# A change to a kernel

A Trainium2 kernel in raw Bass. Each change is traced through the code before it is run; then its result is given, and at the end why.

## The inputs

The reference program's inputs, by name, type and shape:

~~~text
L0_attn_x: float32 [4, 2048, 512]
L0_attn_W_in: float32 [2048, 512]
L0_attn_conv_w: float32 [1024, 1, 4]
L0_attn_conv_b: float32 [1024]
L0_attn_W_B: float32 [64, 1024]
L0_attn_W_C: float32 [1024, 64]
L0_attn_D_param: float32 [1024]
L0_attn_W_out: float32 [512, 1024]
L0_attn_ln_gamma: float32 [512]
L0_attn_ln_beta: float32 [512]
L0_ffn_gate_w: float32 [8, 512]
L0_ffn_ln_gamma: float32 [512]
L0_ffn_ln_beta: float32 [512]
L0_ffn_fc1s: float32 [8, 2048, 512]
L0_ffn_b1s: float32 [8, 2048]
L0_ffn_fc2s: float32 [8, 512, 2048]
L0_ffn_b2s: float32 [8, 512]
~~~

## The kernel

This version passes the check below. Parts that the changes do not touch are left out, as marked.

~~~python
from contextlib import ExitStack
import concourse.bass as bass
from concourse import mybir
from concourse.alu_op_type import AluOpType as ALU
F32 = mybir.dt.float32
F32R = mybir.dt.float32r
BF16 = mybir.dt.bfloat16
U32 = mybir.dt.uint32
ACT = mybir.ActivationFunctionType
AX = mybir.AxisListType
RADD = bass.bass_isa.ReduceOp.add
P = 128
N, D, C, S, E, F = 8192, 512, 1024, 64, 8, 2048
SEQ = 2048
TB = 512
NB = N // TB
BPS = SEQ // TB
J = TB // P
NT = N // P
KD = D // P
NC_ = C // P
NW = 2 * NC_
FT = F // P
CAP = N // E
XW = D + E
EPS = 1e-5
DECAY, INPUT_FACTOR = 0.95, 0.05
LO = 32
HI = CAP // LO
GATE_GAP = 808
EXPERT_GAP = 240
class Counts:
    def __init__(self, nc, stack):
        self.nc, self.stack, self.counts = nc, stack, []
    def count(self, name, start=1):
        c = self.stack.enter_context(self.nc.semaphore(name))
        self.counts.append((c, start))
        return c
    def tick(self, name):
        return self.stack.enter_context(self.nc.semaphore(name))
    def start(self, sp):
        for c, start in self.counts:
            sp.sem_inc(c, start)
class Mem:
    def __init__(self, nc, stack, counts):
        self.nc, self.stack, self.counts = nc, stack, counts
        self.count, self.tick = counts.count, counts.tick
        self.ends_at = {}
    def sb(self, name, shape, dt=F32):
        tile = self.stack.enter_context(self.nc.sbuf_tensor(name, shape, dt))
        self.ends_at[name] = self.nc.sbuf_base
        return tile
    def over(self, name, end, size, shape, dt=F32):
        return self.nc.alloc_sbuf_tensor_at(name, shape, dt, offset=end - size)
def f(ap):
    return ap.bitcast(F32)
class RowEnds:
# ... lines 58 to 92 left out
    def load_x(self, sp, b, j, first_turn=False):
        if not first_turn:
            sp.wait_ge(self.c_fin, (b - 1) * J + j + 1 + 1)
        sp.dma_start(self.x_rows[j][:, :], self.x[b, j]).then_inc(self.c_xt[j], 16)
    def store(self, sp, b, j):
        sp.wait_ge(self.c_fin, b * J + j + 1 + 1)
        sp.dma_start(self.out[b, j], self.res[j][:, :]).then_inc(self.c_st[j], 16)
# ... lines 100 to 118 left out
    def add_beta(self, pool, b, j):
        pool.wait_ge(self.c_s, b * J + j + 1 + 1)
        pool.tensor_tensor(self.x_rows[j][:, :], self.x_rows[j][:, :], self.beta[:, :],
                           ALU.add).then_inc(self.c_sb, 1)
# ... lines 123 to 138 left out
        dve.wait_ge(self.c_po, n + 1 + 1)
        dve.wait_ge(self.c_mv, b * J + 1)
        dve.bn_stats(self.stats[:, j, :], self.res[j][:, :]).then_inc(self.c_bn, 1)
        dve.wait_ge(self.c_bn, n + 1 + 1)
        dve.wait_ge(self.c_rs, b + 1)
        dve.wait_ge(self.c_fin, b * J + 1)
        dve.sem_inc(self.d_tick, 1)
        dve.bn_aggr(self.mv[:, j, :], self.stats[:, j, :]).then_inc(self.c_mv, 1)
    def scale(self, dve, b, j):
        n = b * J + j
        dve.wait_ge(self.c_mv, (b + 1) * J + 1)
        dve.wait_ge(self.c_g, n + 1)
        dve.scalar_tensor_tensor(out=self.res[j][:, :], in0=self.res[j][:, :], scalar=self.mv[:, j, 0:1],
                                 in1=self.gamma[:, :], op0=ALU.subtract, op1=ALU.mult).then_inc(self.c_g, 1)
    def finish(self, dve, b, j):
        n = b * J + j
        dve.wait_ge(self.c_g, n + 1 + 1)
        dve.wait_ge(self.c_rs, b + 1 + 1)
        dve.wait_ge(self.c_sb, n + 1 + 1)
        dve.scalar_tensor_tensor(out=self.res[j][:, :], in0=self.res[j][:, :], scalar=self.rstd[:, j:j + 1],
                                 in1=self.x_rows[j][:, :], op0=ALU.mult, op1=ALU.add).then_inc(self.c_fin, 1)
class Between:
    def __init__(self, m):
        self.c_in_low = m.count("g_wl")
        self.c_gate_rows = m.count("g_gd")
        self.c_xt_store = [m.count(f"g_xs{i}") for i in range(4)]
        self.c_row_end = m.count("g_nb")
        self.c_gate_t = m.count("g_t")
        self.c_scores = m.count("g_se")
        self.c_small_in = m.count("g_win")
        self.c_small_low = m.count("g_sl")
        self.c_tanh = m.count("g_ta")
        self.c_gates = m.count("g_v")
        self.c_th = m.count("m_th")
        self.c_tl = m.count("m_tl")
        self.c_t = m.count("m_t")
        self.c_cv = m.count("m_cv")
        self.c_ho = m.count("m_ho")
        self.c_list_out = m.count("l_out")
class MixerWeights:
    def __init__(self, m):
        self.wb = m.sb("wb", [P, NC_, 2 * S], F32R)
        self.wc_hh = m.sb("wc_hh", [P, C], F32R)
        self.wc_lh = m.sb("wc_lh", [P, C], F32R)
        self.cw = m.sb("cw", [P, NC_, 4])
        self.cb = m.sb("cb", [P, NC_])
        self.dp = m.sb("dp", [P, NC_])
def stage_gate(mem, t, gates, ident, w, ends, ew, banks, sums):
    R = 4
    NG = NB // R
    m = mem
    xt = [m.sb(f"g_x{i}", [P, J, D]) for i in range(R)]
    xnt = [m.sb(f"g_xnt{i}", [P, KD, TB]) for i in range(R)]
    m.sb("g_gap", [P, GATE_GAP])
    gv = m.sb("g_gv", [P, J, E])
    stats = m.sb("g_stats", [P, J, 6])
    mv = [m.sb(f"g_mv{i}", [P, J, 2]) for i in range(2)]
    std = m.sb("g_std", [P, J])
    rstd = [m.sb(f"g_rstd{i}", [P, J]) for i in range(2)]
    shift = [m.sb(f"g_shift{i}", [P, J]) for i in range(2)]
    half = m.sb("g_half", [P, J])
    sc_t = m.sb("g_sc_t", [E, TB])
    tanh = m.sb("g_tanh", [P, J * E])
    gw = m.sb("g_gw", [P, KD, E])
    staged2 = m.over("g_staged2", ends.xn_end, J * D * 4, [P, 4, TB])
    pt = banks[0:KD]
    pst = banks[6][0:E, :]
    psc = banks[7][:, 0:J * E]
    w_raw = ends.res
    w_h, w_l = ew.w1, ew.w2
    c_id = m.count("g_id")
    c_gw = m.count("g_gw_in")
    c_x = [m.count(f"g_x_in{i}") for i in range(R)]
    c_raw = ends.c_raw
    c_wh = m.count("g_wh")
    c_wl = sums.c_in_low
    c_gd = sums.c_gate_rows
    c_xs = sums.c_xt_store
    c_bn = m.count("g_bn")
    c_mv = m.count("g_mv_set")
    c_eps = m.count("g_eps")
    c_rs = m.count("g_rs")
    c_nb = sums.c_row_end
    c_xn = m.count("g_xn")
    c_t = sums.c_gate_t
    c_tc = m.count("g_tc")
    c_th, c_tl = sums.c_th, sums.c_tl
    c_se = sums.c_scores
    c_sr = m.count("g_sr")
    c_sc = m.count("g_sc")
    c_win = sums.c_small_in
    c_sh = m.count("g_sh")
    c_sl = sums.c_small_low
    c_ta = sums.c_tanh
    c_v = sums.c_gates
    p_tick, d_tick = ends.p_tick, ends.d_tick
    t_tick = m.tick("g_ttick")
    x_v = t["x"].rearrange("(b j p) d -> b p j d", p=P, j=J)
    gd_v = t["gate_rows"].rearrange("(b j p) e -> b p j e", p=P, j=J)
    xs_v = t["xt_rows"].rearrange("b p (k n) -> b p k n", k=KD)
    def at(b):
        return 0 if type(b) is int and b == NB - 1 else b + 1
    def store(sp, b):
        sp.wait_ge(c_v, b * 2 + 1 + 1)
        sp.dma_start(gd_v[at(b)], gv[:, :, :]).then_inc(c_gd, 16)
    def gate_values(dve, b):
        dve.wait_ge(c_ta, b + 1 + 1)
        dve.wait_ge(c_gd, 16 * b + 1)
        half_tanh = tanh[:, :].rearrange("p (j e) -> p j e", e=E)
        dve.tensor_scalar(gv[:, :, :], half_tanh, 1.0, 0.5, ALU.add, ALU.mult).then_inc(c_v, 1)
        dve.tensor_scalar(gates[:, :, bass.ds(at(b) * J, J)], tanh[:, :].rearrange("p (j e) -> p e j", e=E),
                          1.0, 0.5, ALU.add, ALU.mult).then_inc(c_v, 1)
    def turn_scores(pe, b):
        pe.wait_ge(c_sr, b + 1 + 1)
        pe.wait_ge(c_ta, b + 1)
        pe.sem_inc(t_tick, 1)
        for j in range(J):
            last = pe.transpose(psc[:, j * E:(j + 1) * E], sc_t[:, j * P:(j + 1) * P],
                                ident[0:E, 0:E])
        last.then_inc(c_sc, 1)
    def turn_tanh(act, b):
        act.wait_ge(c_sc, b + 1 + 1)
        act.wait_ge(c_v, b * 2 + 1)
        act.activation(tanh[:, :], psc, ACT.Tanh).then_inc(c_ta, 1)
    def end_store(sp):
        store(sp, NB - 1)
    def end_values(dve):
        gate_values(dve, NB - 1)
    def end_scores(pe):
        turn_scores(pe, NB - 1)
    def end_tanh(act):
        turn_tanh(act, NB - 1)
    def sync(sp):
        def load_raw(b, i, first=False):
            if not first:
                sp.wait_ge(c_wl, b - R + 1 + 1)
            sp.dma_start(w_raw[i][:, :], t["w_in"][:, bass.ds(b, 1), :].rearrange("p o d -> p (o d)")
                         ).then_inc(c_raw[i], 16)
        def load_x(b, i):
            sp.dma_start(xt[i][:, :, :], x_v[at(b)]).then_inc(c_x[i], 16)
        def store_xt(b, i):
            sp.wait_ge(c_tc, (b + 1) * KD + 1)
            sp.dma_start(xs_v[at(b)], xnt[i][:, :, :]).then_inc(c_xs[i], 16)
        def group(h, first=False, last=False):
            for i in range(R):
                b = h * R + i
                sp.wait_ge(c_t, (b + 1) * KD + 1)
                load_x(NB - R + i if last else b + R, i)
                if not (first and i == 0):
                    store(sp, b - 1)
                store_xt(b, i)
                load_raw(NB - R + i if last else b + R, i)
        load_x(0, 0)
        sp.dma_start(gw[:, :, :], t["gate_w"]).then_inc(c_gw, 16)
        load_x(1, 1)
        m.counts.start(sp)
        for i in range(2, R):
            load_x(i, i)
        for i in range(R):
            load_raw(i, i, True)
        group(0, first=True)
        with sp.Fori(1, NG - 2) as h:
            group(h)
        sp.dma_start(staged2[0:S, 0:2, :], t["w_c"]).then_inc(c_win, 16)
        sp.dma_start(staged2[S:P, 0:2, :], t["w_c"]).then_inc(c_win, 16)
        sp.dma_start(staged2[:, 2, :], t["w_b"]).then_inc(c_win, 16)
        group(NG - 2, last=True)
        sp.dma_start(w.cw[:, :, :], t["conv_w"]).then_inc(c_win, 16)
        sp.dma_start(w.cb[:, :], t["conv_b"]).then_inc(c_win, 16)
        sp.dma_start(w.dp[:, :], t["d_param"]).then_inc(c_win, 16)
        sp.dma_start(ends.gamma[:, :], t["ln_g"].to_broadcast([P, D])).then_inc(c_win, 16)
        sp.dma_start(ends.beta[:, :], t["ln_b"].to_broadcast([P, D])).then_inc(c_win, 16)
        for i in range(R):
            store(sp, NB - R + i - 1)
            if i < R - 1:
                store_xt(NB - R + i, i)
    def gpsimd(pool):
        pool.wait_ge(c_id, 0 + 1)
        pool.memset(ident[:, :], 0.0).then_inc(c_id, 1)
        pool.memset(half[:, :], -0.5).then_inc(c_id, 1)
        pool.wait_ge(c_id, 2 + 1)
        pool.affine_select(out=ident[:, :], in_=ident[:, :], compare_op=ALU.not_equal, fill=1.0,
                           base=0, pattern=[[-1, P]], channel_multiplier=1).then_inc(c_id, 1)
        def turn(b, i):
            here = bass.ds(at(b) * J, J)
            pool.wait_ge(c_mv, (b + 1) * J + 1)
            pool.wait_ge(c_rs, b + 1)
            if type(b) is not int or b >= 2:
                pool.wait_ge(c_xn, (b - 1) * J + 1)
            pool.sem_inc(p_tick, 1)
            pool.tensor_scalar(std[:, :], mv[i % 2][:, :, 1], EPS, None, ALU.add).then_inc(c_eps, 1)
            pool.wait_ge(c_eps, b + 1 + 1)
            pool.tensor_tensor(rstd[i % 2][:, :], std[:, :], half[:, :], ALU.pow).then_inc(c_rs, 1)
            pool.wait_ge(c_rs, b + 1 + 1)
            pool.tensor_tensor(shift[i % 2][:, :], mv[i % 2][:, :, 0], rstd[i % 2][:, :],
                               ALU.mult).then_inc(c_nb, 1)
            pool.wait_ge(c_nb, 4 * b + 1 + 1)
            pool.sem_inc(p_tick, 1)
            pool.tensor_scalar(shift[i % 2][:, :], shift[i % 2][:, :], -1.0, None, ALU.mult).then_inc(c_nb, 1)
            pool.wait_ge(c_nb, 4 * b + 2 + 1)
            pool.sem_inc(p_tick, 1)
            pool.tensor_copy(ends.row_scale[:, here], rstd[i % 2][:, :]).then_inc(c_nb, 1)
            pool.tensor_copy(ends.row_shift[:, here], shift[i % 2][:, :]).then_inc(c_nb, 1)
        def w_low(b, i):
            tile = bass.ds(b, 1)
            pool.wait_ge(c_wh, b + 1 + 1)
            pool.sem_inc(p_tick, 1)
            pool.tensor_tensor(w_l[:, tile, :].rearrange("p o d -> p (o d)"), w_raw[i][:, :],
                               f(w_h[:, tile, :]).rearrange("p o d -> p (o d)"),
                               ALU.subtract).then_inc(c_wl, 1)
        for i in range(R):
            turn(i, i)
            w_low(i, i)
        with pool.Fori(1, NG - 1) as h:
            for i in range(R):
                turn(h * R + i, i)
                w_low(h * R + i, i)
        for i in range(R):
            turn(NB - R + i, i)
            w_low(NB - R + i, i)
        pool.wait_ge(c_sh, 2 + 1)
        pool.tensor_tensor(w.wc_lh[0:S, :], staged2[0:S, 0:2, :].rearrange("p a b -> p (a b)"),
                           f(w.wc_hh[0:S, :]), ALU.subtract).then_inc(c_sl, 1)
        pool.wait_ge(c_sh, 3 + 1)
        pool.tensor_tensor(w.wb[:, :, S:2 * S], staged2[:, 3, :].rearrange("p (c s) -> p c s", s=S),
                           f(w.wb[:, :, 0:S]), ALU.subtract).then_inc(c_sl, 1)
    def vector(dve):
        def statistics(b, h, i):
            dve.wait_ge(c_x[i], h * 16 + 16 + 1)
            dve.wait_ge(c_mv, b * J + 1)
            for j in range(J):
                dve.bn_stats(stats[:, j, :], xt[i][:, j, :]).then_inc(c_bn, 1)
            dve.wait_ge(c_bn, (b + 1) * J + 1)
            if type(b) is not int or b >= 2:
                dve.wait_ge(c_nb, (b - 1) * 4 + 1)
                dve.wait_ge(c_xn, (b - 1) * J + 1)
            dve.sem_inc(d_tick, 1)
            for j in range(J):
                dve.bn_aggr(mv[i % 2][:, j, :], stats[:, j, :]).then_inc(c_mv, 1)
        def normalise(b, i):
            dve.wait_ge(c_rs, b + 1 + 1)
            for j in range(J):
                dve.tensor_scalar(xt[i][:, j, :], xt[i][:, j, :], mv[i % 2][:, j, 0:1],
                                  rstd[i % 2][:, j:j + 1], ALU.subtract, ALU.mult).then_inc(c_xn, 1)
        def group(h, first=False, last=False):
            for i in range(R):
                b = h * R + i
                normalise(b, i)
                if first and i == 0:
                    statistics(1, 0, 1)
                if not (last and i >= R - 2):
                    statistics(b + 2, h + 1 if i >= R - 2 else h, (i + 2) % R)
                if not (first and i == 0):
                    gate_values(dve, b - 1)
        statistics(0, 0, 0)
        group(0, first=True)
        with dve.Fori(1, NG - 1) as h:
            group(h)
        dve.wait_ge(c_win, 48 + 1)
        dve.tensor_scalar(staged2[:, 3, :], staged2[:, 2, :], INPUT_FACTOR, None,
                          ALU.mult).then_inc(c_id, 1)
        group(NG - 1, last=True)
        for k in range(KD):
            dve.wait_ge(c_th, k + 1 + 1)
            dve.tensor_tensor(ew.yt_l[0][:, k, :], pt[k][:, :], f(ew.yt_h[0][:, k, :]),
                              ALU.subtract).then_inc(c_tl, 1)
    def tensor(pe):
        def group(h, first=False):
            for i in range(R):
                b = h * R + i
                pe.wait_ge(c_xn, (b + 1) * J + 1)
                for k in range(KD):
                    pe.wait_ge(c_tc, ((b - 1) * KD + k + 1 if not (first and i == 0) else 0) + 1)
                    for j in range(J):
                        last = pe.transpose(pt[k][:, j * P:(j + 1) * P],
                                            xt[i][:, j, k * P:(k + 1) * P], ident[:, :])
                    last.then_inc(c_t, 1)
                if not (first and i == 0):
                    turn_scores(pe, b - 1)
                pe.wait_ge(c_sr, b + 1)
                for k in range(KD):
                    pe.wait_ge(c_tc, b * KD + k + 1 + 1)
                    pe.matmul(pst, gw[:, k, :], xnt[i][:, k, :], start=(k == 0),
                              stop=(k == KD - 1)).then_inc(c_se, 1)
        pe.wait_ge(c_id, 3 + 1)
        pe.wait_ge(c_gw, 16 + 1)
        group(0, first=True)
        with pe.Fori(1, NG) as h:
            group(h)
    def scalar(act):
        def w_high(b, h, i):
            act.wait_ge(c_raw[i], h * 16 + 16 + 1)
            tile = bass.ds(b, 1)
            act.copy(w_h[:, tile, :].rearrange("p o d -> p (o d)"), w_raw[i][:, :]).then_inc(c_wh, 1)
        def group(h, first=False, last=False):
            for i in range(R):
                b = h * R + i
                if last and i == R - 1:
                    w_high(b, h, i)
                if not first:
                    act.wait_ge(c_xs[i], h * 16 + 1)
                for k in range(KD):
                    act.wait_ge(c_t, b * KD + k + 1 + 1)
                    act.copy(xnt[i][:, k, :], pt[k][:, :]).then_inc(c_tc, 1)
                    if last and i == R - 1:
                        act.copy(ew.yt_h[0][:, k, :], pt[k][:, :]).then_inc(c_th, 1)
                if not (first and i == 0):
                    turn_tanh(act, b - 1)
                if not (last and i == R - 1):
                    w_high(b, h, i)
                act.wait_ge(c_se, (b + 1) * KD + 1)
                act.wait_ge(c_sc, b + 1)
                act.copy(sc_t[:, :], pst).then_inc(c_sr, 1)
        group(0, first=True)
        with act.Fori(1, NG - 1) as h:
            group(h)
        act.wait_ge(c_win, 48 + 1)
        act.copy(w.wc_hh[:, :], staged2[:, 0:2, :].rearrange("p a b -> p (a b)")).then_inc(c_sh, 1)
        act.copy(w.wc_lh[S:P, :], staged2[S:P, 0:2, :].rearrange("p a b -> p (a b)")).then_inc(c_sh, 1)
        act.wait_ge(c_id, 4 + 1)
        act.copy(w.wb[:, :, 0:S], staged2[:, 3, :].rearrange("p (c s) -> p c s", s=S)).then_inc(c_sh, 1)
        group(NG - 1, last=True)
    return sync, gpsimd, vector, tensor, scalar, end_store, end_values, end_scores, end_tanh
class Experts:
    def __init__(self, m, t, ends):
        self.t = t
        self.w1 = m.sb("w_h", [P, NW, D], F32R)
        self.w2 = m.sb("w_l", [P, NW, D], F32R)
        self.w1r = m.over("w1r", m.ends_at["w_h"], FT * D * 4, [P, FT, D])
        self.w2r = m.over("w2r", m.ends_at["w_l"], FT * D * 4, [P, FT, D])
        self.yt_h = [m.sb("xt_h", [P, KD, TB], F32R)]
        self.yt_l = [m.sb("xt_l", [P, KD, TB], F32R)]
        self.rows = m.sb("rows", [P, J, XW])
        self.gamma = m.sb("f_ln_g", [P, D])
        self.beta = m.sb("f_ln_b", [P, D])
        self.idx = m.sb("idx", [P, (2 * E + 1) * J], U32)
        self.idx_c = [m.sb(f"idx_c{i}", [P, J], U32) for i in range(2)]
        self.kept = [m.sb(f"kept{i}", [P, J, E]) for i in range(2)]
        self.stats = m.sb("f_stats", [P, J, 6])
        self.mv = m.sb("f_mv", [P, J, 2])
        self.std = m.sb("f_std", [P, J])
        self.rstd = m.sb("f_rstd", [P, J])
        self.c_w = [m.count(f"f_w{i}") for i in range(FT)]
        self.c_small = m.count("f_small")
        self.c_idx = m.count("f_idx")
        self.c_ga = [m.tick(f"f_ga{j}") for j in range(J)]
        self.c_sc = [m.tick(f"f_sc{j}") for j in range(J)]
        self.c_ix = m.count("f_ix")
        self.c_kp = m.count("f_kp")
        self.c_bn = m.count("f_bn")
        self.c_mv = m.count("f_mv")
        self.c_eps = m.count("f_eps")
        self.c_rs = m.count("f_rs")
        self.c_g = m.count("f_g")
        self.c_nm = m.count("f_nm")
        self.p_tick, self.d_tick = ends.p_tick, ends.d_tick
    def load(self, sp, e, i):
        sp.dma_start(self.w1r[:, i, :], self.t["fc1"][e, i]).then_inc(self.c_w[i], 16)
        sp.dma_start(self.w2r[:, i, :], self.t["fc2"][e, i]).then_inc(self.c_w[i], 16)
    def take_list(self, pool, g, i):
        pool.wait_ge(self.c_idx, 16 + 1)
        pool.sem_inc(self.p_tick, 1)
        pool.tensor_copy(self.idx_c[i][:, :], self.idx[:, bass.ds(g * J, J)]).then_inc(self.c_ix, 1)
    def gather(self, pool, g, j, i=0):
        pool.wait_ge(self.c_ix, g + 1 + 1)
        pool.wait_ge(self.c_kp, g + 1)
        pool.sem_inc(self.p_tick, 1)
        pool.indirect_dma_start(
            out=self.rows[:, j, 0:D], out_offset=None, in_=self.t["x"][:, :],
            in_offset=bass.IndirectOffsetOnAxis(ap=self.idx_c[i][:, j:j + 1], axis=0),
        ).then_inc(self.c_ga[j], 16)
    def gather_gates(self, pool, g, j, i=0):
        pool.wait_ge(self.c_mv, (g + 1) * J + 1)
        pool.sem_inc(self.p_tick, 1)
        pool.indirect_dma_start(
            out=self.rows[:, j, D:XW], out_offset=None, in_=self.t["gate_rows"][:, :],
            in_offset=bass.IndirectOffsetOnAxis(ap=self.idx_c[i][:, j:j + 1], axis=0),
        ).then_inc(self.c_ga[j], 16)
    def inverse_std(self, pool, g, half):
        for j in range(J):
            n = g * J + j
            pool.wait_ge(self.c_mv, n + 1 + 1)
            pool.wait_ge(self.c_rs, n + 1)
            pool.sem_inc(self.p_tick, 1)
            pool.tensor_scalar(self.std[:, j:j + 1], self.mv[:, j, 1:2], 1.0 + EPS, EPS * EPS, ALU.mult,
                               ALU.add).then_inc(self.c_eps, 1)
            pool.wait_ge(self.c_eps, n + 1 + 1)
            pool.tensor_tensor(self.rstd[:, j:j + 1], self.std[:, j:j + 1], half[:, 0:1],
                               ALU.pow).then_inc(self.c_rs, 1)
    def statistics(self, dve, g, j):
        n = g * J + j
        dve.wait_ge(self.c_ga[j], 32 * g + 16)
        dve.wait_ge(self.c_mv, n + 1)
        dve.bn_stats(self.stats[:, j, :], self.rows[:, j, 0:D]).then_inc(self.c_bn, 1)
        dve.wait_ge(self.c_bn, n + 1 + 1)
        dve.wait_ge(self.c_nm, g * J + 1)
        dve.sem_inc(self.d_tick, 1)
        dve.bn_aggr(self.mv[:, j, :], self.stats[:, j, :]).then_inc(self.c_mv, 1)
    def normalise(self, dve, g, j):
        n = g * J + j
        dve.wait_ge(self.c_small, 16 * 2 + 1)
        dve.wait_ge(self.c_rs, n + 1 + 1)
        dve.wait_ge(self.c_mv, n + 1 + 1)
        dve.wait_ge(self.c_g, n + 1)
        dve.scalar_tensor_tensor(out=self.rows[:, j, 0:D], in0=self.rows[:, j, 0:D], scalar=self.mv[:, j, 0:1],
                                 in1=self.gamma[:, :], op0=ALU.subtract, op1=ALU.mult).then_inc(self.c_g, 1)
        dve.wait_ge(self.c_g, n + 1 + 1)
        dve.scalar_tensor_tensor(out=self.rows[:, j, 0:D], in0=self.rows[:, j, 0:D], scalar=self.rstd[:, j:j + 1],
                                 in1=self.beta[:, :], op0=ALU.mult, op1=ALU.add).then_inc(self.c_nm, 1)
    def keep(self, dve, g, i):
        for j in range(J):
            dve.wait_ge(self.c_ga[j], 32 * (g + 1))
        dve.tensor_copy(self.kept[i][:, :, :], self.rows[:, :, D:XW]).then_inc(self.c_kp, 1)
ROUNDS = 3
BISECT_BLOCKS = 9
assert ROUNDS * BISECT_BLOCKS >= 26
PREFIX_BLOCK = BISECT_BLOCKS
SLOT_BLOCK = PREFIX_BLOCK + 1
HOT_BLOCK = SLOT_BLOCK + 1
HOT_BLOCKS = 4
HOT_AT = (0, 1, 2, 3, 3, 4, 5, 6)
PLACE_AT = (0, 1, 2, 3, 4, 4, 5, 6)
NONE = 4096.0
EG = P // HI
TQ = NT // (HOT_BLOCKS * len(HOT_AT))
LAST = NB - 1
assert HOT_BLOCK + HOT_BLOCKS == LAST
class Lists:
    def __init__(self, m, gates, thr, slots_d, ew, sums):
        EN = E * NT
        self.gates, self.thr, self.slots_d, self.ew = gates, thr, slots_d, ew
        self.gt = m.sb("l_gt", [P, EN], BF16)
        self.eq = m.sb("l_eq", [P, EN], BF16)
        self.run_gt = m.sb("l_run_gt", [P, EN])
        self.run_eq = m.sb("l_run_eq", [P, EN])
        self.hi = m.sb("l_hi", [P, E, NT], BF16)
        self.lo = m.sb("l_lo", [P, E, NT], BF16)
        self.lo1 = [m.sb(f"l_lo1_{i}", [P, TQ, E, LO], BF16) for i in range(2)]
        self.both = m.sb("l_both", [P, 2, EG * 2 * LO])
        self.token_f = m.over("l_token_f", m.ends_at["l_lo1_0"], TQ * E * LO * 2, [P, 2, LO])
        self.token = m.over("l_token", m.ends_at["l_lo1_1"], TQ * E * LO * 2, [P, 2, LO], U32)
        self.total = m.sb("l_total", [P, E])
        self.before = m.sb("l_before", [P, P], BF16)
        self.ones = m.sb("l_ones", [P, P], BF16)
        self.one = m.sb("l_one", [P, 1])
        self.digit = m.sb("l_digit", [P, LO], BF16)
        self.tile_no = m.sb("l_tile", [P, NT])
# ... lines 586 to 615 left out
    def by_expert(self, ap):
        return ap.rearrange("p (e r) -> p e r", e=E)
    def done(self, dve, ins):
        ins.then_inc(self.c_v, 1)
        self.v += 1
        dve.wait_ge(self.c_v, self.v + 1)
    def masks(self, dve):
        thr_b = self.thr[:, :].rearrange("p (e o) -> p e o", o=1).to_broadcast([P, E, NT])
        dve.tensor_tensor(self.by_expert(self.gt[:, :]), self.gates[:, :, :], thr_b, ALU.is_gt).then_inc(self.c_mask, 1)
        dve.tensor_tensor(self.by_expert(self.eq[:, :]), self.gates[:, :, :], thr_b,
                          ALU.is_equal).then_inc(self.c_mask, 1)
# ... lines 627 to 636 left out
    def minus_own(self, dve, pb, run):
        dve.tensor_tensor(run[:, :], run[:, :], pb[:, :], ALU.subtract).then_inc(self.c_pu, 1)
    def plus_before(self, dve, pb, n, run):
        dve.wait_ge(self.c_pre, n + 1)
        dve.wait_ge(self.c_pu, n - 1 + 1)
        dve.tensor_tensor(run[:, :], run[:, :], pb[:, :], ALU.add).then_inc(self.c_pu, 1)
    def gt_running(self, dve, pb):
        self.running(dve, pb, 1, self.run_gt)
        self.done(dve, dve.tensor_copy(self.total[:, :],
                                       self.by_expert(self.run_gt[:, :])[:, :, NT - 1:NT].rearrange("p e o -> p (e o)")))
        self.minus_own(dve, pb, self.run_gt)
    def eq_running(self, dve, pb):
        self.running(dve, pb, 3, self.run_eq)
        self.minus_own(dve, pb, self.run_eq)
    def add_total(self, dve):
        dve.wait_ge(self.c_pu, 4 + 1)
        total = self.total[:, :].rearrange("p (e o) -> p e o", o=1).to_broadcast([P, E, NT])
        self.done(dve, dve.tensor_tensor(self.by_expert(self.run_eq[:, :]), self.by_expert(self.run_eq[:, :]), total,
                                         ALU.add))
    def only_kept(self, dve, n, run, mask):
        dve.wait_ge(self.c_pu, n + 1)
        self.done(dve, dve.scalar_tensor_tensor(out=run[:, :], in0=run[:, :], scalar=NONE, in1=mask[:, :],
                                                op0=ALU.subtract, op1=ALU.mult))
    def slots(self, dve):
        self.done(dve, dve.scalar_tensor_tensor(out=self.run_gt[:, :], in0=self.run_gt[:, :], scalar=NONE,
                                                in1=self.run_eq[:, :], op0=ALU.add, op1=ALU.add))
        self.done(dve, dve.tensor_copy(self.slot_i, self.run_gt[:, :]))
    def digits(self, dve):
        self.done(dve, dve.tensor_scalar(self.hi_i, self.slot_i, 5, None, ALU.logical_shift_right))
        self.done(dve, dve.tensor_scalar(self.slot_i, self.slot_i, LO - 1, None, ALU.bitwise_and))
    def digits_out(self, dve):
        self.done(dve, dve.tensor_copy(self.hi[:, :, :], self.by_expert(self.hi_i)))
        self.done(dve, dve.tensor_copy(self.lo[:, :, :], self.by_expert(self.slot_i)))
    def one_hot(self, dve, i):
        digits = self.digit[:, :].rearrange("p (a b l) -> p a b l", a=1, b=1).to_broadcast([P, TQ, E, LO])
        def spread(x):
            tiles = x[:, :, i * TQ:(i + 1) * TQ]
            return tiles.rearrange("p e (t o) -> p t e o", o=1).to_broadcast([P, TQ, E, LO])
# ... lines 675 to 724 left out
def stage_mixer(mem, t, gates, thr, ident, w, ends, ew, banks, sums, slots_d, gate_ends):
    TAPS = 3
    SG = 5
    WO = 4
# ... lines 729 to 798 left out
    def sync(sp):
        def load_rows(b):
            sp.dma_start(next_x, t["xt_rows"][b]).then_inc(c_rows, 16)
        def load_raw(c):
            if c >= 4:
                sp.wait_ge(c_wl, c - 4 + 1 + 1)
            sp.dma_start(w_raw[c % 4][:, :], t["w_out"][:, c, :]).then_inc(c_win[c % 4], 16)
        def store_wo(c):
            sp.wait_ge(c_wl, c + 1 + 1)
            sp.dma_start(wo_d[c], f(wo[:, c % WO, :, :])).then_inc(c_ws, 16)
        def turn(b):
            sp.wait_ge(c_tl, (b + 1) * KD + 1)
            load_rows(b + 1)
            for j in range(J):
                ends.store(sp, b - 1, j)
                ends.load_x(sp, b, j)
        def expert_tile(b, i):
            sp.wait_ge(c_ag, b * NW + i + 1 + 1)
            ew.load(sp, 0, i)
# ... lines 818 to 834 left out
        for i in range(4):
            sp.wait_ge(sums.c_xt_store[i], 16 * (NB // 4 - i // 3) + 1)
        load_rows(1)
        sp.wait_ge(sums.c_in_low, NW + 1)
# ... lines 839 to 853 left out
    def gpsimd(pool):
# ... lines 855 to 865 left out
        def w_low(c):
            pool.wait_ge(c_wh, c + 1 + 1)
            pool.tensor_tensor(wo[:, c % WO, 1, :], w_raw[c % 4][:, :], f(wo[:, c % WO, 0, :]),
                               ALU.subtract).then_inc(c_wl, 1)
        def halo_in(b, c, first_turn=False):
            n = b * NC_ + c
            if c == 0 and not first_turn:
                pool.wait_ge(c_hh, 2 * b + 1)
                pool.wait_ge(c_hl, b + 1)
                pool.wait_ge(c_car, b + 1)
            if not (first_turn and c < 2):
                pool.wait_ge(c_cv, TAPS * (n - 1) + 1)
                pool.wait_ge(c_ho, n - 1 + 1)
# ... lines 879 to 886 left out
        def new_sequence(b):
            pool.wait_ge(c_hi, NC_ * b + 1)
            pool.wait_ge(c_ho, NC_ * b + 1)
            pool.sem_inc(p_tick, 1)
            pool.tensor_copy(halo[:, :, :].rearrange("p c o -> p (c o)"), zeros[:, :]).then_inc(c_h0, 1)
        def load_wo(b, c):
            pool.wait_ge(c_ws, 16 * NC_ + 1)
            pool.wait_ge(c_o, b * NC_ + c - WO + 1 + 1)
            pool.sem_inc(p_tick, 1)
            pool.dma_start(wo[:, c % WO, :, :], wo_d[c]).then_inc(c_wo[c % WO], 16)
        def turn(b, last=False):
            halo_in(b, 0)
            halo_in(b, 1)
            for c in range(WO):
                load_wo(b, c)
            for c in range(NC_):
                halo_out(b, c)
                if c + 2 < NC_:
                    halo_in(b, c + 2)
                if last and c == 3:
                    pool.wait_ge(c_tl, (LAST + 1) * KD + 1)
                    pool.wait_ge(sums.c_gate_rows, 16 * NB + 1)
                    ew.take_list(pool, 0, 0)
                if last and c >= 4:
                    ew.gather(pool, 0, c - 4)
            pool.wait_ge(c_ul, (b + 1) * NC_ + 1)
            ends.twice_scale(pool, b - 1)
            for j in range(J):
                ends.add_beta(pool, b - 1, j)
            ends.inverse_std(pool, b - 1)
            if last:
                ew.inverse_std(pool, 0, ends.half)
                for j in range(J):
                    ew.gather_gates(pool, 0, j)
            for c in range(WO, NC_):
                load_wo(b, c)
        new_sequence(0)
        pool.wait_ge(c_h0, 1 + 1)
        halo_in(0, 0, True)
        halo_in(0, 1, True)
        for c in range(NC_):
            halo_out(0, c)
            if c + 2 < NC_:
                halo_in(0, c + 2, True)
        for c in range(NC_):
            w_low(c)
        ls.constants(pool, c_set, 7)
        with pool.Fori(1, BPS) as b:
            turn(b)
        with pool.Fori(1, NB // BPS - 1) as q:
            new_sequence(q * BPS)
            pool.wait_ge(c_h0, q + 1 + 1)
            pool.sem_inc(p_tick, 1)
            with pool.Fori(0, BPS) as r:
                turn(q * BPS + r)
        new_sequence(NB - BPS)
        pool.wait_ge(c_h0, NB // BPS + 1)
        pool.sem_inc(p_tick, 1)
        with pool.Fori(NB - BPS, LAST) as b:
            turn(b)
        turn(LAST, last=True)
    def scalar(act):
        def w_high(c):
            act.wait_ge(c_win[c % 4], 16 * (NW // 4 + c // 4 + 1) + 1)
            if c >= WO:
                act.wait_ge(c_o, c - WO + 1 + 1)
                act.wait_ge(c_ws, 16 * WO + 1)
            act.copy(wo[:, c % WO, 0, :], w_raw[c % 4][:, :]).then_inc(c_wh, 1)
        def t_high(b, k):
            if k == 0:
                act.wait_ge(c_rows, 16 * (b + 1) + 1)
                act.wait_ge(c_ag, (b + 1) * NW + 1)
            act.copy(xt_h[:, k, :], next_x[:, k * TB:(k + 1) * TB]).then_inc(c_th, 1)
        def group_high(k):
            act.wait_ge(c_t, k + 1 + 1)
            act.copy(xt_h[:, k, :], ring[k % 2][:, :]).then_inc(c_th, 1)
        def in_a(b, c, first_turn=False):
            n = b * NC_ + c
            if not (first_turn and c < 2):
                act.wait_ge(c_cv, TAPS * (n - 1) + 1)
                act.wait_ge(c_ho, n - 1 + 1)
            act.wait_ge(c_ag, b * NW + c + 1 + 1)
            act.copy(xin[c % 2][:, 3:3 + TB], ring[c % 2][:, :]).then_inc(c_x, 1)
            act.wait_ge(c_yl, b * NC_ + 1)
            act.activation(u[:, c, :], ring[c % 2][:, :], ACT.Identity, bias=w.cb[:, c:c + 1],
                           scale=w.cw[:, c, 3:4]).then_inc(c_ev, 1)
        def u_pair(b, c):
            n = b * NC_ + c
            act.wait_ge(c_cv, TAPS * (n + 1) + 1)
            act.activation(u[:, c, :], u[:, c, :], ACT.Silu).then_inc(c_u, 1)
            act.wait_ge(c_u, n + 1 + 1)
            if c < 2:
                act.wait_ge(c_o, b * NC_ + 1)
            else:
                act.wait_ge(c_b, n - 1 + 1)
            act.copy(u_h[c % 2][:, :], u[:, c, :]).then_inc(c_uh, 1)
        def in_g(b, c):
            n = b * NC_ + c
            act.wait_ge(c_y2, b * NC_ + 1 if c < SG else n - SG + 1 + 1)
            act.wait_ge(c_ag, b * NW + NC_ + c + 1 + 1)
            act.activation(sg[:, c % SG, :], ring[c % 2][:, :], ACT.Silu).then_inc(c_ev, 1)
        def h_high(b):
            if type(b) is int and b == 0:
                act.wait_ge(sums.c_gates, 2 * NB + 1)
                act.wait_ge(sums.c_gate_rows, 16 * NB + 1)
            act.wait_ge(c_c, b * NC_ + 1)
            act.wait_ge(c_h, b + 1 + 1)
            act.copy(h_hh[:, :], h).then_inc(c_hh, 1)
            act.copy(h_hl[0:S, :], h[0:S, :]).then_inc(c_hh, 1)
        def y_high(b, c):
            n = b * NC_ + c
            act.wait_ge(c_o, b * NC_ + 1 if c < 2 else n - 1 + 1)
            act.wait_ge(c_y2, n + 1 + 1)
            act.copy(y_h[c % 2][:, :], u[:, c, :]).then_inc(c_yh, 1)
        def turn(b, first_turn=False, hot=None, last=False):
            def side(c):
                if hot is not None:
                    for k, at in enumerate(HOT_AT):
                        if at == c:
                            ls.numbers(act, hot * len(HOT_AT) + k)
            for c in range(NC_):
                in_a(b, c, first_turn)
                if first_turn and c == 0:
                    end_tanh(act)
                if c >= 1:
                    u_pair(b, c - 1)
            in_g(b, 0)
            u_pair(b, NC_ - 1)
            in_g(b, 1)
            if not first_turn:
                ends.sum_rows(act, b - 1, 0)
                ends.sum_rows(act, b - 1, 1)
            in_g(b, 2)
            h_high(b)
            if not first_turn:
                ends.sum_rows(act, b - 1, 2)
                ends.sum_rows(act, b - 1, 3)
            in_g(b, 3)
            if first_turn:
                w_high(0)
                w_high(1)
            in_g(b, 4)
            y_high(b, 0)
            in_g(b, 5)
            side(0)
            y_high(b, 1)
            if first_turn:
                w_high(2)
                w_high(3)
            in_g(b, 6)
            side(1)
            y_high(b, 2)
            if first_turn:
                w_high(4)
            in_g(b, 7)
            side(2)
            y_high(b, 3)
            side(3)
            if first_turn:
                w_high(5)
            for k in range(KD):
                y_high(b, 4 + k)
                side(4 + k)
                if first_turn and k < 2:
                    w_high(6 + k)
                if not last:
                    t_high(b, k)
                elif k >= 1:
                    group_high(k - 1)
                ends.normal_rows(act, b, k)
            if last:
                group_high(KD - 1)
        act.wait_ge(sums.c_small_in, 16 * 8 + 1)
        act.wait_ge(sums.c_small_low, 2 + 1)
        act.wait_ge(sums.c_row_end, 4 * NB + 1)
        act.wait_ge(c_set, 7 + 1)
        turn(0, True)
        with act.Fori(1, HOT_BLOCK) as b:
            turn(b)
        for k in range(HOT_BLOCKS):
            turn(HOT_BLOCK + k, hot=k)
        turn(LAST, last=True)
    def vector(dve):
        dve.wait_ge(sums.c_small_in, 16 * 8 + 1)
        dve.wait_ge(c_set, 7 + 1)
        def t_low(n, k, last=False):
            dve.wait_ge(c_th, n + 1 + 1)
            dve.tensor_tensor(xt_l[:, k, :], ring[k % 2][:, :] if last else next_x[:, k * TB:(k + 1) * TB],
                              f(xt_h[:, k, :]), ALU.subtract).then_inc(c_tl, 1)
        def conv(b, c):
            n = b * NC_ + c
            x_ = xin[c % 2]
            dve.wait_ge(c_hi, n + 1 + 1)
            dve.wait_ge(c_ev, b * NW + c + 1 + 1)
            for q in range(1, TAPS + 1):
                dve.wait_ge(c_cv, TAPS * n + q - 1 + 1)
                dve.scalar_tensor_tensor(out=u[:, c, :], in0=x_[:, 3 - q:3 - q + TB],
                                         scalar=w.cw[:, c, 3 - q:4 - q], in1=u[:, c, :],
                                         op0=ALU.mult, op1=ALU.add).then_inc(c_cv, 1)
        def u_low(b, c):
            dve.wait_ge(c_uh, b * NC_ + c + 1 + 1)
            dve.tensor_tensor(u_l[c % 2][:, :], u[:, c, :], f(u_h[c % 2][:, :]),
                              ALU.subtract).then_inc(c_ul, 1)
        def scan(b):
            dve.wait_ge(c_b, (b + 1) * NC_ + 1)
            dve.wait_ge(c_ho, (b + 1) * NC_ + 1)
            dve.wait_ge(c_hh, 2 * b + 1)
            dve.wait_ge(c_hl, b + 1)
            dve.wait_ge(c_car, b + 1)
            dve.tensor_tensor_scan(h, decay[:, 0:1].to_broadcast([P, TB]), pb[:, :], carry[:, 0:1],
                                   ALU.mult, ALU.add).then_inc(c_h, 1)
            dve.wait_ge(c_h, b + 1 + 1)
            dve.tensor_copy(carry[:, :], h[:, TB - 1:TB]).then_inc(c_car, 1)
        def h_low(b):
            dve.wait_ge(c_hh, 2 * b + 1 + 1)
            dve.tensor_tensor(h_hl[S:P, :], h[0:S, :], f(h_hh[0:S, :]), ALU.subtract).then_inc(c_hl, 1)
        def y_turn(b, c):
            n = b * NC_ + c
            dve.wait_ge(c_c, n + 1 + 1)
            dve.scalar_tensor_tensor(out=u[:, c, :], in0=u[:, c, :], scalar=w.dp[:, c:c + 1],
                                     in1=pc[:, :], op0=ALU.mult, op1=ALU.add).then_inc(c_y1, 1)
            dve.wait_ge(c_ev, b * NW + NC_ + c + 1 + 1)
            dve.wait_ge(c_y1, n + 1 + 1)
            dve.tensor_tensor(u[:, c, :], u[:, c, :], sg[:, c % SG, :], ALU.mult).then_inc(c_y2, 1)
        def y_low(b, c):
            dve.wait_ge(c_yh, b * NC_ + c + 1 + 1)
            dve.tensor_tensor(y_l[c % 2][:, :], u[:, c, :], f(y_h[c % 2][:, :]),
                              ALU.subtract).then_inc(c_yl, 1)
        def count(n):
            dve.wait_ge(c_cand, n + 1 + 1)
            dve.wait_ge(c_cnt, n + 1)
            dve.tensor_tensor(ge, gates[:, :, :],
                              cand[:, :].rearrange("p (e o) -> p e o", o=1).to_broadcast([P, E, NT]),
                              ALU.is_ge).then_inc(c_ge, 1)
            dve.wait_ge(c_ge, n + 1 + 1)
            dve.tensor_reduce(cnt[:, :], ge, AX.X, ALU.add).then_inc(c_cnt, 1)
        def halve(n):
            dve.wait_ge(c_tot, n + 1 + 1)
            dve.tensor_scalar(gain[:, :], pb[:, 0:E], float(CAP), step[:, 0:1],
                              ALU.is_ge, ALU.mult).then_inc(c_gain, 1)
            dve.wait_ge(c_gain, n + 1 + 1)
            dve.tensor_tensor(thr[:, :], thr[:, :], gain[:, :], ALU.add).then_inc(c_thr, 1)
            dve.tensor_scalar(step[:, :], step[:, :], 0.5, None, ALU.mult).then_inc(c_thr, 1)
            dve.wait_ge(c_thr, 2 * n + 2 + 1)
            dve.tensor_scalar(cand[:, :], thr[:, :], step[:, 0:1], None, ALU.add).then_inc(c_cand, 1)
        def bisect(b, c):
            if c in (3, 5, 7):
                halve(b * ROUNDS + c // 2 - 1)
            if c in (1, 3, 5):
                count(b * ROUNDS + c // 2)
        def prefix(c):
            if c == 1:
                dve.wait_ge(c_thr, 2 * ROUNDS * BISECT_BLOCKS + 1)
                dve.wait_ge(c_cnt, ROUNDS * BISECT_BLOCKS + 1)
                dve.wait_ge(c_set, 13 + 1)
                ls.masks(dve)
            if c == 3:
                ls.gt_running(dve, pb)
            if c == 6:
                ls.plus_before(dve, pb, 2, ls.run_gt)
        def slots(c):
            if c == 1:
                ls.only_kept(dve, 2, ls.run_gt, ls.gt)
            if c == 3:
                ls.eq_running(dve, pb)
            if c == 6:
                ls.plus_before(dve, pb, 4, ls.run_eq)
            if c == 7:
                ls.add_total(dve)
                ls.only_kept(dve, 4, ls.run_eq, ls.eq)
        def hots(k, c):
            if k == 0 and c == 0:
                ls.slots(dve)
                ls.digits(dve)
                ls.digits_out(dve)
            for i, at in enumerate(HOT_AT):
                if at == c:
                    ls.one_hot(dve, k * len(HOT_AT) + i)
            if c == NC_ - 1:
                ls.gather_up(dve, pb, k)
            if c == NC_ - 1 and k == HOT_BLOCKS - 1:
                ls.tokens(dve)
        def expert_rows(c):
            if c < 2:
                ew.statistics(dve, 0, 2 * c)
                ew.statistics(dve, 0, 2 * c + 1)
            if 1 <= c < 1 + J:
                ew.normalise(dve, 0, c - 1)
            if c == J:
                ew.keep(dve, 0, 0)
        def turn(b, with_end, side, lag=0):
            for c in range(NC_):
                conv(b, c)
                if c == 0 and not with_end:
                    end_values(dve)
                if c >= 1:
                    u_low(b, c - 1)
            u_low(b, NC_ - 1)
            if with_end:
                for j in range(J):
                    ends.take(dve, b - 1, j)
            scan(b)
            h_low(b)
            if with_end:
                for j in range(J):
                    ends.statistics(dve, b - 1, j)
            for c in range(NC_):
                y_turn(b, c)
                if with_end and c < J:
                    ends.scale(dve, b - 1, c)
                if with_end and c == J:
                    ends.finish(dve, b - 1, J - 1)
                if 5 + lag <= c:
                    t_low((b + 1) * KD + c - 5 - lag, c - 5 - lag, lag > 0)
                y_low(b, c)
                if with_end and c < J - 1:
                    ends.finish(dve, b - 1, c)
                side(c)
            for k in range(NC_ - 5 - lag, KD):
                t_low((b + 1) * KD + k, k, lag > 0)
        def new_sequence(b):
            dve.wait_ge(c_car, b + 1)
            dve.wait_ge(c_h, b + 1)
            dve.memset(carry[:, :], 0.0).then_inc(c_car0, 1)
# ... lines 1211 to 1235 left out
    def tensor(pe):
# ... lines 1237 to 1264 left out
        def out_share(b, c, first_turn):
# ... lines 1266 to 1270 left out
            for j in range(J):
                if c == 0 and not first_turn:
                    pe.wait_ge(c_po, (b - 1) * J + j + 1 + 1)
                r = slice(j * P, (j + 1) * P)
# ... lines 1275 to 1279 left out
        def transposes(k):
            for j in range(J):
                last = pe.transpose(ring[k % 2][:, j * P:(j + 1) * P], rows[:, j, k * P:(k + 1) * P],
                                    ident[:, :])
            last.then_inc(c_t, 1)
# ... lines 1285 to 1292 left out
        def tally(b, c):
            n = b * ROUNDS + c // 2
            pe.wait_ge(c_cnt, n + 1 + 1)
            pe.matmul(pb[:, 0:E], ones, cnt[:, :], start=True, stop=True).then_inc(c_tot, 1)
        def bisect(b, c):
            if c in (1, 3, 5):
                tally(b, c)
# ... lines 1300 to 1313 left out
        def hots(k, c):
            for i, at in enumerate(PLACE_AT):
                if at == c:
                    ls.place(pe, pb, k * len(HOT_AT) + i, i == 0, i == len(HOT_AT) - 1)
        def turn(b, first_turn, side, last=False):
            for c in range(NC_):
                in_step(b, c)
                if c == 0 and first_turn:
                    end_scores(pe)
                if c >= 3:
                    if c == 3:
                        gate_pb(b)
                        if first_turn:
                            pe.wait_ge(sums.c_tanh, NB + 1)
                            pe.wait_ge(sums.c_small_low, 2 + 1)
                    share_b(b, c - 3)
            in_step(b, 8)
            share_b(b, 5)
            in_step(b, 9)
            share_b(b, 6)
            in_step(b, 10)
            share_b(b, 7)
            in_step(b, 11)
            in_step(b, 12)
            chan(b, 0)
            in_step(b, 13)
            chan(b, 1)
            in_step(b, 14)
            out_share(b, 0, first_turn)
            side(0)
            chan(b, 2)
            in_step(b, 15)
            for c in range(1, NC_):
                out_share(b, c, first_turn)
                side(c)
                if last and c >= 4:
                    next_turn(b, c - 4)
                if c + 2 < NC_:
                    chan(b, c + 2)
        def gate_pb(b):
            if type(b) is not int or b <= BISECT_BLOCKS:
                pe.wait_ge(c_gain, b * ROUNDS + 1)
            elif b == SLOT_BLOCK:
# ... lines 1357 to 1370 left out
def stage_experts(mem, t, ident, ends, ew, banks, sums):
    G = 2 * E
    T_AT = (9, 11, 13, 14)
    m = mem
    def slot(name):
        return m.sb(name, [P, D], F32R)
# ... lines 1377 to 1439 left out
    def gpsimd(pool):
        def hold():
            pool.sem_inc(p_tick, 1)
        pool.wait_ge(sums.c_cv, 3 * all_out + 1)
        for j in range(J):
            pool.dma_start(first[:, j, :], t["b1"][:, 0:FT]).then_inc(c_sc[j], 16)
        pool.memset(b1[:, E * FT:(E + 1) * FT], 0.0).then_inc(c_pad, 1)
        def gather(g, i):
            for j in range(J):
                pool.wait_ge(c_sc[j], 16 * (g - 1) + 16)
            ew.take_list(pool, g, i)
            pool.wait_ge(c_t, g * KD + 1)
            for j in range(J):
                ew.gather(pool, g, j, i)
        def gather_gates(g, i):
            for j in range(J):
                ew.gather_gates(pool, g, j, i)
        def scatter(g, i):
            for j in range(J):
                pool.wait_ge(c_sc[j], 16 * g + 16)
                pool.wait_ge(ends.c_st[j], 16 * NB + 1)
            for j in range(J):
                pool.wait_ge(c_rw, g * J + j + 1 + 1)
                hold()
                pool.indirect_dma_start(
                    out=t["out"][:, :], in_=res[j][:, :], in_offset=None, compute_op=ALU.add,
                    out_offset=bass.IndirectOffsetOnAxis(ap=idx_c[i][:, j:j + 1], axis=0),
                ).then_inc(c_sc[j], 16)
        pool.wait_ge(sums.c_t, KD + 1)
        ends.twice_scale(pool, NB - 1)
        for j in range(J):
            ends.add_beta(pool, NB - 1, j)
        ends.inverse_std(pool, NB - 1)
        with pool.Fori(0, E) as e:
            for i in range(2):
                g = 2 * e + i
                gather(g + 1, 1 - i)
                ew.inverse_std(pool, g + 1, ends.half)
                gather_gates(g + 1, 1 - i)
                scatter(g, i)
        for j in range(J):
            pool.wait_ge(c_sc[j], 16 * G + 16)
    def scalar(act):
        def w_high(n, s):
            act.copy(w1h[s % 4][:, :], w1r[:, s % FT, :]).then_inc(c_wh, 1)
            act.copy(w2h[s % 4][:, :], w2r[:, s % FT, :]).then_inc(c_wh, 1)
        def t_high(g, k, i):
            act.wait_ge(c_t, g * KD + k + 1 + 1)
            act.copy(yt_h[i][:, k, :], pt[k % 2][:, :]).then_inc(c_th, 1)
# ... lines 1489 to 1516 left out
    def vector(dve):
# ... lines 1518 to 1522 left out
        def t_low(g, k, i):
            dve.wait_ge(c_th, g * KD + k + 1 + 1)
            dve.tensor_tensor(yt_l[i][:, k, :], pt[k % 2][:, :], f(yt_h[i][:, k, :]),
                              ALU.subtract).then_inc(c_tl, 1)
        def keep(g, i):
            dve.wait_ge(c_rw, (g - 1) * J + 1)
            ew.keep(dve, g, i)
        def bias(g, e, i):
            dve.wait_ge(c_ge, (g - 1) * FT + 1 if type(g) is not int or g else 1)
            dve.sem_inc(d_tick, 1)
            dve.tensor_copy(b1c[i][:, :], b1[:, bass.ds(e * FT, FT)]).then_inc(c_b1, 1)
# ... lines 1534 to 1586 left out
        def three(dst, ah, al, bh, bl, start, stop):
            pe.matmul(dst, ah, bh, start=start, stop=False)
            pe.matmul(dst, ah, bl, start=False, stop=False)
            return pe.matmul(dst, al, bh, start=False, stop=stop)
# ... lines 1591 to 1631 left out
def build(nc, t):
    t["gate_rows"] = nc.dram_tensor("gate_rows", (N, E), F32, kind="Internal").ap()
    t["xt_rows"] = nc.dram_tensor("xt_rows", (NB, P, KD * TB), F32, kind="Internal").ap()
    t["wo_halves"] = nc.dram_tensor("wo_halves", (C, 2, D), F32, kind="Internal").ap()
    slots_d = nc.dram_tensor("slots", (E * HI, LO), U32, kind="Internal").ap()
    with ExitStack() as stack:
        counts = Counts(nc, stack)
        m = Mem(nc, stack, counts)
        banks = [stack.enter_context(nc.psum_tensor(f"bank{i}", [P, TB], F32)) for i in range(8)]
# ... lines 1641 to 1644 left out
        sums = Between(m)
# ... lines 1646 to 1657 left out
            def _(sp):
                gate[0](sp)
                mixer[0](sp)
                experts[0](sp)
            @block.gpsimd
            def _(pool):
                gate[1](pool)
                mixer[1](pool)
                experts[1](pool)
            @block.vector
            def _(dve):
                gate[2](dve)
                mixer[2](dve)
                experts[2](dve)
            @block.tensor
            def _(pe):
                gate[3](pe)
                mixer[3](pe)
                experts[3](pe)
            @block.scalar
            def _(act):
                gate[4](act)
                mixer[4](act)
                experts[4](act)
SHAPES = {
# ... lines 1683 to 1686 left out
def kernel(**i):
# ... lines 1688 to 1691 left out
    def by_channel(v):
        return v.reshape(NC_, P, -1).transpose(1, 0, 2)
# ... lines 1694 to 1714 left out
    t = {k: nc.dram_tensor(f"{k}_in", s, F32, kind="ExternalInput").ap() for k, s in SHAPES.items()}
    t["out"] = nc.dram_tensor("out_dram", (N, D), F32, kind="ExternalOutput").ap()
# ... lines 1717 to 1720 left out
~~~

## The check

Each version is built for the chip and then run in the instruction-level simulator with its race detector on. The run must end, and the outputs must be finite and agree with the reference within bounds. A version can fail by a data race, a semaphore race, a deadlock, NaN or inf, wrong values, a read of memory that it has not written, or a refusal by the build. The simulator fills memory that was never written with NaN and refuses most reads of bytes that still belong to an earlier tile.

## Change 1, to the kernel above

~~~diff
--- before.py
+++ after.py
@@ -276,9 +276,6 @@
                          ).then_inc(c_raw[i], 16)
         def load_x(b, i):
             sp.dma_start(xt[i][:, :, :], x_v[at(b)]).then_inc(c_x[i], 16)
-        def store_xt(b, i):
-            sp.wait_ge(c_tc, (b + 1) * KD + 1)
-            sp.dma_start(xs_v[at(b)], xnt[i][:, :, :]).then_inc(c_xs[i], 16)
         def group(h, first=False, last=False):
             for i in range(R):
                 b = h * R + i
@@ -286,7 +283,6 @@
                 load_x(NB - R + i if last else b + R, i)
                 if not (first and i == 0):
                     store(sp, b - 1)
-                store_xt(b, i)
                 load_raw(NB - R + i if last else b + R, i)
         load_x(0, 0)
         sp.dma_start(gw[:, :, :], t["gate_w"]).then_inc(c_gw, 16)
@@ -310,8 +306,6 @@
         sp.dma_start(ends.beta[:, :], t["ln_b"].to_broadcast([P, D])).then_inc(c_win, 16)
         for i in range(R):
             store(sp, NB - R + i - 1)
-            if i < R - 1:
-                store_xt(NB - R + i, i)
     def gpsimd(pool):
         pool.wait_ge(c_id, 0 + 1)
         pool.memset(ident[:, :], 0.0).then_inc(c_id, 1)
@@ -442,6 +436,9 @@
                     act.copy(xnt[i][:, k, :], pt[k][:, :]).then_inc(c_tc, 1)
                     if last and i == R - 1:
                         act.copy(ew.yt_h[0][:, k, :], pt[k][:, :]).then_inc(c_th, 1)
+                if not (last and i == R - 1):
+                    act.wait_ge(c_tc, (b + 1) * KD + 1)
+                    act.dma_start(xs_v[at(b)], xnt[i][:, :, :]).then_inc(c_xs[i], 16)
                 if not (first and i == 0):
                     turn_tanh(act, b - 1)
                 if not (last and i == R - 1):
~~~

### Trace

1. The hunks in order.
   - Hunk 1 removes SP's `store_xt`: its wait on `c_tc` and its DMA from `xnt[i]` to `xs_v[at(b)]`, which added 16 to `c_xs[i]`.
   - Hunk 2 drops its call in SP's `group`, b = 0..11.
   - Hunk 3 drops the tail calls, b = 12, 13, 14.
   - Hunk 4 adds to ACT's `group`, after the KD copies, a wait `c_tc >= (b+1)*KD+1` and the same DMA, skipped for `last and i == R - 1`.

2. Number of stores. KD = 4, R = 4, NB = 16, NG = 4. ACT runs `group(0)`, `Fori(1, 3)`, then `group(3, last=True)`, so b = 0..15, and only b = 15 is skipped. Slots i = 0, 1, 2 get four stores each and i = 3 gets three. Mixer SP waits for `16 * (NB // 4 - i // 3) + 1`: 65, 65, 65 and 49. With a start of 1 the totals are exactly those.

3. Addresses. `at(0)` = 1, `at(9)` = 10, `at(14)` = 15. Blocks 1..15 of `xt_rows` are written once each, as before. The last turn, b = 15, holds block 0 and goes to `yt_h`, and `load_rows` starts at 1. Both sides are P × KD × TB in F32, SBUF to DRAM, with no cast or transpose. The Trainium skill's page on DMA lists ACT as a hardware-DGE issuer for plain copies, so the operand is legal there. The register-valued b inside `act.Fori` already serves ACT waits and `bass.ds(b, 1)`.

4. Does the DMA read `xnt[i]` before ACT's copies have landed? Issue order would not be enough. The new wait settles it: at b = 0 it needs 5, which is start 1 plus four `then_inc(c_tc, 1)`; at b = 9 it needs 41; at b = 14 it needs 61. Only these copies raise `c_tc`, so the wait covers all four slices of this b.

5. Can ACT overwrite `xnt[i]` while its store still reads? The next use of the slot opens with `act.wait_ge(c_xs[i], h * 16 + 1)`: 17 at h = 1, 33 at h = 2, 49 at h = 3. Each equals all earlier stores of that slot in full, and the next store on it is issued only after that wait. So one store per semaphore is in flight, and the wait cannot be met by a mixture of two DMAs. PE's reads of `xnt[i]` are separate, held by `act.wait_ge(c_se, (b + 1) * KD + 1)`; reads beside the DMA's read are harmless.

6. Is the start increment of `c_xs[i]` ordered before ACT's first DMA? SP raises the counts in creation order. `c_xs` comes from `Between`, while `c_tc` is created later in `stage_gate`, and ACT's wait for 5 needs the start of `c_tc`. SP's increment of `c_xs` therefore precedes it.

7. Waits that left SP with the removed block: `c_tc >= (b+1)*KD+1` for b = 0..14. What remains on SP, looked at one by one:
   - `load_x(b + R, i)` overwrites `xt[i]`; it came before `store_xt` in the loop and has `c_t >= (b+1)*KD+1`, after all transposes of b. Those follow `c_xn`, so DVE is done too.
   - `load_raw` has `c_wl >= b + 2` for its slot, and `w_low` itself follows `c_wh`.
   - `store(sp, b)` has `c_v`, and `gate_values` waits `c_gd >= 16*b+1` before rewriting `gv`.
   - The `staged2` and small-weight loads go to memory that no printed gate line uses earlier. Placement of `ends.gamma` and `ends.beta` is left out.

8. Does mixer SP lose an order it needs? It waits on the `c_xt_store` values of step 2, and each of those DMAs was issued behind ACT's `c_tc` wait. So by `load_rows(1)` it knows `c_tc` up to b = 14, as before. Mixer lines 818 to 834 are left out and cannot be judged.

9. Could ACT block? The new wait is on its own copies, which depend on `c_t` already waited for. The next `c_xs` wait depends on a DMA already issued by ACT itself. At h = 1, i = 0 it needs the store of b = 0, four turns back. SP no longer waits on `c_tc`, so no cycle is closed through SP; `turn_tanh` and `w_high` simply come later. `c_raw` for `w_high` comes from SP, which needs only `c_wl`, `c_t` and `c_v` of earlier turns.

10. Names. `xs_v`, `at`, `c_xs` and `c_tc` are locals of `stage_gate` visible in `scalar`. No printed line still calls `store_xt`.

11. Weighing. No fault was found. The riskiest access is the DMA's read of `xnt[i]` right behind the copies on the same engine, closed by `act.wait_ge(c_tc, (b + 1) * KD + 1)`; reuse is closed by the `c_xs[i]` wait. A residual doubt lies in left-out placements. The forecast is a pass.

Verdict before the run: it passes the check (chance of passing: 91 in 100).

### Result

The version failed with a data race.

~~~text
RaceCondition: Single-core race (core 0)
WRITE(u) without proper synchronization with prior op READ(g_xnt0) that updates g_xs0 to 65, but this WRITE only waited on g_xs0 >= 49. The prior op is SDMA packets on HWDGE queue of Activation (qActDynamicHW) engines 0,1,2,3,4,5,6,7,8,9,10,11,12,13,14,15 (#12 on engine 0).
Prior Instruction I-12755 : ACT DMACopy wait:S[g_tc]>=53 out=[dt.float32@xt_rows_set+3407872:[[2048, 128], [1, 2048]]] in=[dt.float32@g_xnt0_set:[[2048, 128], [1, 2048]]] queue=qActDynamicHW mode=Copy oob_is_err=True cce_op=AluOpType.bypass single_packet=False ant_dge_precooked=True  update:S[g_xs0]+=16
Current Instruction I-12837 : ACT Activation wait:S[m_yl]>=1 out=[dt.float32@u_set+512:[[4096, 128], [1, 512]]] in=[dt.float32@bank5_set:[[512, 128], [1, 512]], dt.float32@cb_set+1:[[8, 128], [1, 1]], dt.float32@cw_set+7:[[32, 128], [1, 1]], 0] func=ActivationFunctionType.Identity  update:S[m_ev]++1
~~~

## Trying a fix

ACT's activation into `u` in `in_a(0, 1)` overlaps `g_xnt0`, still read by the block 12 store. That store raises `g_xs0` from 49 to 65; ACT's last wait there was 49. Before the change, `store_xt(12, 0)` sat on SP's ring ahead of `store(sp, 12)`, whose later writes follow its reads engine by engine. `end_tanh` waits `c_v` >= 31, hence `gate_values(14)` and `c_gd` >= 225, which covers stores 0 to 13. Hunk 4's move to ACT's queue dropped that order; blocks 13 and 14 lose theirs too. The repair must order those three completions before the gate-row stores. SP waits at the places of hunk 3's removed calls restore this for every engine behind `c_gd`; an ACT wait alone would not cover other writers.

~~~diff
--- before.py
+++ after.py
@@ -307,4 +307,6 @@
         for i in range(R):
             store(sp, NB - R + i - 1)
+            if i < R - 1:
+                sp.wait_ge(c_xs[i], 16 * R + 1)
     def gpsimd(pool):
         pool.wait_ge(c_id, 0 + 1)
~~~

Each slot 0 to 2 gets four stores, so 65 is its full count. `store(sp, 12)`, 13 and 14 now follow the completions for blocks 12, 13 and 14, and `c_gd` carries that to ACT before `in_a(0, 1)`. ACT issues those DMAs needing only gate-row stores already sent, so no cycle closes. The remaining risk is a left-out writer that relied on another order of SP's ring; it looks small. Chance of passing: 89 in 100.

The patched version passed the check.

The patch cures the fault: the run confirms that the reported race is gone and no other fault showed, though the patched version was not run on a chip. It keeps the stores on ACT; three gate-row stores now wait for completions. One sentence of the try claims too much: `c_gd` >= 225 covers `store` 0 to 13, so before `in_a(0, 1)` it carries only the completions for blocks 12 and 13 to ACT. That for block 14 comes with `store(sp, 14)`, behind the wait `c_gd` >= 241 in `end_values`. "must order" is too strong: for the reported write, a wait on ACT for the full count before `turn(0, True)` would also do. "would not cover other writers" guesses at left-out lines; no printed line shows one.

## Why change 1 failed

The rule, from the Trainium skill's DMA page: within one queue of one DMA engine, a later descriptor's completion implies that earlier reads ended, though not earlier writes; across queues a wait for the full completion count orders. Before the change a gate-row store behind each of these reads, on SP's queue, protected the buffers.

A chip has no such order across the queues either: `u` could enter `xt_rows` block 13. Several ACT turns lie between, so a hit may be rare (not run).

The trace in hindsight. Step 5 stopped too early. It listed the `c_xs[i]` waits up to 49, while step 2 had counted a final 65. No step asked who on ACT waits for the fourth store before the buffers pass to the mixer. The four printed waits ahead of `turn(0, True)` are on `c_small_in`, `c_small_low`, `c_row_end` and `c_set`, none of them on `c_xt_store`.

Step 7 listed only the removed `c_tc` waits and missed the order that the stores had by their place on SP's queue.

Step 8 checked only SP, whose `c_xt_store` waits reach ACT through `c_rows` in `t_high`, after the `u` writes of `in_a`. Step 11's claim that "reuse is closed by the `c_xs[i]` wait" holds only inside the gate loop. The placement of `u` stands in a left-out line, but the missing wait for the final count could be seen in the printed ones.

To carry over. When a DMA moves to another issuing queue, check which later completions on the old queue covered its read, and follow its last trips past the loop into the next stage: every engine that reuses the source must be ordered behind the end of the last read, for example by a wait for the final count or by the full completion of a later DMA behind it in the same queue on each engine that it uses.
